# A change to a kernel

A Trainium2 kernel in raw Bass. Each change is traced through the code before it is run; then its result is given, and at the end why.

## The inputs

The reference program's inputs, by name, type and shape:

~~~text
x: float32 [256, 512]
src: int32 [8192]
dst: int32 [8192]
edge_attr_512: float32 [8192, 512]
node_vec1: float32 [256, 1]
L0_gnn_gcn_W: float32 [7, 512, 512]
L0_gnn_gcn_b: float32 [7, 512]
L0_gnn_norm_g: float32 [7, 512]
L0_gnn_norm_b: float32 [7, 512]
L0_gnn_vn_emb: float32 [512]
L0_gnn_vn_W1: float32 [6, 512, 512]
L0_gnn_vn_b1: float32 [6, 512]
L0_gnn_vn_g: float32 [6, 512]
L0_gnn_vn_beta: float32 [6, 512]
L0_gnn_vn_W2: float32 [6, 512, 512]
L0_gnn_vn_b2: float32 [6, 512]
L1_gnn_f_w1: float32 [64, 16]
L1_gnn_f_b1: float32 [16]
L1_gnn_f_w2: float32 [16, 16]
L1_gnn_f_b2: float32 [16]
L1_gnn_s1_w: float32 [4, 16, 512]
L1_gnn_s1_b: float32 [4, 512]
L1_gnn_b1_w: float32 [4, 16, 512]
L1_gnn_b1_b: float32 [4, 512]
L1_gnn_wq: float32 [4, 512, 512]
L1_gnn_bq: float32 [4, 512]
L1_gnn_wk: float32 [4, 512, 512]
L1_gnn_bk: float32 [4, 512]
L1_gnn_wv: float32 [4, 512, 512]
L1_gnn_bv: float32 [4, 512]
L1_gnn_wo: float32 [4, 512, 512]
L1_gnn_bo: float32 [4, 512]
L1_gnn_s2_w: float32 [4, 16, 512]
L1_gnn_s2_b: float32 [4, 512]
L1_gnn_b2_w: float32 [4, 16, 512]
L1_gnn_b2_b: float32 [4, 512]
L1_gnn_m_w1: float32 [4, 512, 512]
L1_gnn_m_b1: float32 [4, 512]
L1_gnn_m_w2: float32 [4, 512, 512]
L1_gnn_m_b2: float32 [4, 512]
L2_gnn_wc: float32 [512, 512]
L2_gnn_wn: float32 [512, 512]
L2_gnn_bias: float32 [512]
L3_gnn_path_coeffs: float32 [64]
L3_gnn_path_indices: int32 [64, 3]
~~~

## The kernel

This version passes the check below. Parts that the changes do not touch are left out, as marked.

~~~python
from contextlib import ExitStack
import concourse.bass as bass
import concourse.mybir as mybir
import numpy as np
F32 = mybir.dt.float32
BF16 = mybir.dt.bfloat16
I32 = mybir.dt.int32
ALU = mybir.AluOpType
ACT = mybir.ActivationFunctionType
AX = mybir.AxisListType
P = 128
N = 256
NT = N // P
D = 512
CT = D // P
E = 8192
ET = E // P
LAYERS = 7
BLOCKS = 4
HEADS = 4
DH = D // HEADS
NF = 32
NC = 16
SEGS, EXT, PATHS = 16, 32, 64
SIZES = [10, 14, 14, 14, 12]
GROUPS = len(SIZES)
TG = max(SIZES)
START = [sum(SIZES[:g]) for g in range(GROUPS + 1)]
assert START[GROUPS] == ET
RING = 4
SETS = 5
SUMMED = PATHS - 4 * SETS
SUMMED_FIRST = 16
SUMMED_PER_SET = (SUMMED - SUMMED_FIRST) // (SETS - 1)
assert SUMMED_FIRST + SUMMED_PER_SET * (SETS - 1) == SUMMED
STEPS = 2 * SUMMED
EDGE_AT = [0, 3, 0, 3, 0]
SOURCE_AT = [1, 4, 2, 1, 4]
SUM_AT = [2, 1, 4, 2, 1]
SPREAD_AT = 3
ZERO_CUT = (2, 8)
HOT = 8
FILL = 6
BY_ACT = 3
LN_EPS = 1e-5
MSG_EPS = 1e-7
AHEAD = 2
CONSTS = 18
MASKED = -1e30
TINY = 1e-30
DEN_SCALE = float(2.0 ** 40)
DEN_SHIFT = float(40 * np.log(2.0))
DEN_TINY = float(2.0 ** -60)
TWO_PI = 2 * np.pi
PI_A = 6.28125
PI_B = float(np.floor((TWO_PI - PI_A) * 2 ** 24) / 2 ** 24)
PI_C = float(TWO_PI - PI_A - PI_B)
ROUND = 12582912.0
PI_CLIP = 3.1415925
COL_A = [("norm_g", LAYERS), ("norm_b", LAYERS), ("vn_emb", 1), ("vn_g", LAYERS - 1), ("vn_beta", LAYERS - 1)]
COL_B = [("vn_b1", LAYERS - 1), ("vn_b2", LAYERS - 1), ("bq", BLOCKS), ("bk", BLOCKS), ("m_b1", BLOCKS)]
def column_table():
    at, col = {}, 0
    for name, n in COL_A + COL_B:
        at[name] = col
        col += CT * n
    return at, CT * sum(n for _, n in COL_A), CT * sum(n for _, n in COL_B)
LN_L0_LAST, LN_L1_IN, LN_BLOCK, LN_L2, LN_L3 = 7, 8, 9, 17, 18
OUT_L2, OUT_L3 = LN_L1_IN + 1, LN_L1_IN + 2
TR_L2 = LAYERS
VN_HIDDEN, VN_OUT = 6, 2
class Steps:
    def __init__(self, eng, sem):
        self.eng, self.sem, self.base, self.n = eng, sem, 0, 0
    def link(self, ins):
        self.mark(ins)
        self.await_marked()
    def mark(self, ins):
        self.n += 1
        ins.then_inc(self.sem, 1)
    def await_marked(self):
        self.eng.wait_ge(self.sem, self.base + self.n)
    def enter(self, it, per):
        self.outer, self.start, self.per = self.base, self.base + self.n, per
        self.base, self.n = it * per + self.start, 0
    def leave(self, times):
        assert self.n == self.per, self.n
        self.base, self.n = self.start, self.per * times
def gnn_stack_kernel(nc, A, out):
    COL, NCOL_A, NCOL_B = column_table()
    ctx = ExitStack()
    with ctx:
        def sb(name, shape, dt=F32):
            return ctx.enter_context(nc.sbuf_tensor(name, shape, dt))
        def sem(name):
            return ctx.enter_context(nc.semaphore(name))
        PS = ctx.enter_context(nc.psum_tensor("PS", [P, 8, 512], F32))
        def chunks(bank):
            return PS[:, bank:bank + 2, :].rearrange("p b (c n) -> p (b c) n", n=N)
        GW = TG * D
# ... lines 101 to 103 left out
        W = big[:, GW:GW + 6 * CT * D]
        wbuf = [W[:, i * CT * D:(i + 1) * CT * D].rearrange("p (c n) -> p c n", c=CT) for i in range(6)]
        R = big[:, 3 * GW:3 * GW + 10 * 1024]
        spare = big[:, 3 * GW + 10 * 1024:5 * GW]
        def region(k, n=1):
            return R[:, 1024 * k:1024 * (k + n)]
        def as_c(ap):
            return ap.rearrange("p (c n) -> p c n", c=CT)
        def as_t(ap):
            return ap.rearrange("p (t n) -> p t n", t=NT)
# ... lines 114 to 136 left out
        prod = tail[:, 0:RING * TG * EXT].rearrange("p (r j u) -> p r j u", r=RING, u=EXT)
# ... lines 138 to 142 left out
        def hotd(j):
            return hotd_xn[:, j, :] if j < 4 else hotd_more[:, j - 4, :]
        rows_all = spare[:, N:N + 3 * PATHS].bitcast(I32)
        lane = sb("lane", [P, 1])
        negcol = sb("negcol", [P, 2, SETS])
        setcoef = sb("setcoef", [P, SETS])
        place = part[SPREAD_AT].rearrange("p j d -> p (j d)")
        spread_rows = place[:, 0:SETS * D].rearrange("p (s h n) -> p s h n", s=SETS, n=N)
        set_sums = place[:, SETS * D:SETS * D + SETS * N].rearrange("p (s n) -> p s n", s=SETS)
# ... lines 152 to 156 left out
        iota_f = sb("iota_f", [P, N])
# ... lines 158 to 173 left out
        zero, ln_tiny, den_shift, one, ln_eps = (consts[:, i:i + 1] for i in range(5))
# ... lines 175 to 205 left out
        def strip(g):
            return slice(32 * g, 32 * g + NC + 1)
        b1_rows = spare[0:1, N + 256:N + 256 + (LAYERS - 1) * D]
        path = sb("path", [1, (PATHS + AHEAD) * 4], I32)
        path_raw = sb("path_raw", [1, PATHS * 3], I32)
        coef = sb("coef", [P, PATHS])
        x_in, edges_in, par_in, gb_in = map(sem, ["x_in", "edges_in", "par_in", "gb_in"])
        noise_in, path_in, path_clear = map(sem, ["noise_in", "path_in", "path_clear"])
        w_in = [sem(f"w_in{i}") for i in range(6)]
        tabw_in = [sem(f"tabw_in{i}") for i in range(2)]
        x2_in = [sem(f"x2_in{g}") for g in range(GROUPS)]
        x1_in = [sem(f"x1_in{g}") for g in range(GROUPS)]
        h_kept = sem("h_kept")
        out_done = sem("out_done")
        zeroed, consts_set, edges_f, hot_ready, src_squared, src_hot, hot_used, cnt_set, cntT_done = map(
            sem, ["zeroed", "consts_set", "edges_f", "hot_ready", "src_squared", "src_hot", "hot_used", "cnt_set",
                  "cntT_done"])
        par_turned, cols_set = map(sem, ["par_turned", "cols_set"])
        angle_set, emb_set, cond_a, cond_z, cond_e, cond_s, cond_b, cond_set = map(
            sem, ["angle_set", "emb_set", "cond_a", "cond_z", "cond_e", "cond_s", "cond_b", "cond_set"])
        st_set, ln_var, ln_est, ln_out, tr_done, yT_done = map(
            sem, ["st_set", "ln_var", "ln_est", "ln_out", "tr_done", "yT_done"])
        bias_added = sem("bias_added")
        dve_step, act_step, pool_step = sem("dve_step"), sem("act_step"), sem("pool_step")
        b1_in, hT_ready, vn_hidden, vn_var, vn_est, vn_act, vn_half, vn_set = map(
            sem, ["b1_in", "hT_ready", "vn_hidden", "vn_var", "vn_est", "vn_act", "vn_half", "vn_set"])
        m_ready, md_ready, mT_done, mdT_done, ex_ready, mex_ready, den_done, num_done, rec_est, z_ready, conv_done = map(
            sem, ["m_ready", "md_ready", "mT_done", "mdT_done", "ex_ready", "mex_ready", "den_done", "num_done",
                  "rec_est", "z_ready", "conv_done"])
        tab_done, tab_ready, y_ready, yT_ready, q_done, k_done, v_done, q_ready, k_ready, v_ready = map(
            sem, ["tab_done", "tab_ready", "y_ready", "yT_ready", "q_done", "k_done", "v_done", "q_ready", "k_ready",
                  "v_ready"])
        sc_done, smax_ready, exp_ready, p_ready, pT_done, pT_act, pT_dve, o_done, o_ready, proj_done = map(
            sem, ["sc_done", "smax_ready", "exp_ready", "p_ready", "pT_done", "pT_act", "pT_dve", "o_done", "o_ready",
                  "proj_done"])
        up_done, up_ready, down_done = map(sem, ["up_done", "up_ready", "down_done"])
        beta_done, beta_ready, alpha_done, gamma_done = map(sem, ["beta_done", "beta_ready", "alpha_done", "gamma_done"])
        h_ready, hot_squared, hotd_ready, acc_zero, path_step, tile_summed, final = map(
            sem, ["h_ready", "hot_squared", "hotd_ready", "acc_zero", "path_step", "tile_summed", "final"])
        segment_in, lanes_set, negcol_set, set_ready, set_used, place_squared, place_ready, sums_out = map(
            sem, ["segment_in", "lanes_set", "negcol_set", "set_ready", "set_used", "place_squared", "place_ready", "sums_out"])
        h_rows = nc.dram_tensor("h_rows", (N, D), F32, kind="Internal").ap()
        block = ctx.enter_context(nc.Block())
        def halves(bank):
            return PS[:, bank, :].rearrange("p (t d) -> p t d", t=NT)
        def turned_tile(bank):
            return PS[:, bank, :].rearrange("p (c n) -> p c n", c=CT)
        def bias_of(i):
            k = min(i, 3)
            return brow[:, k * D:(k + 1) * D]
        def rows(ap):
            return ap.rearrange("(c p) n -> p c n", p=P)
        def one_row(ap):
            return ap.rearrange("(a n) -> a n", a=1)
        def nodes(ap):
            return ap.rearrange("(t p) d -> p t d", p=P)
        @block.sync
        def _(sp):
            def load_w(i, weight, bias):
                sp.dma_start(wbuf[i], rows(weight)).then_inc(w_in[i], 16)
                if bias is not None:
                    sp.dma_start(bias_of(i), spread(one_row(bias))).then_inc(w_in[i], 16)
            def spread(row):
                return row.to_broadcast([P, D])
            def load_tab(i, b):
                ws, bs, wb, bb = [("s1_w", "s1_b", "b1_w", "b1_b"), ("s2_w", "s2_b", "b2_w", "b2_b")][i]
                for g in range(4):
                    weight, bias = ((ws, bs), (wb, bb))[g // 2]
                    sp.dma_start(tabw[32 * g:32 * g + NC, i, :], A["L1_gnn_" + weight][b, :, :]).then_inc(tabw_in[i], 16)
                    sp.dma_start(tabw[32 * g + NC:32 * g + NC + 1, i, :],
                                 A["L1_gnn_" + bias][bass.ds(b, 1), :]).then_inc(tabw_in[i], 16)
            sp.dma_start(src_i[:], A["src"].rearrange("(p t) -> p t", t=ET)).then_inc(edges_in, 16)
            sp.dma_start(dst_i[:], A["dst"].rearrange("(p t) -> p t", t=ET)).then_inc(edges_in, 16)
# ... lines 279 to 292 left out
            sp.dma_start(path_raw[:], A["L3_gnn_path_indices"].rearrange("(a k) c -> a (k c)", a=1)).then_inc(path_in, 16)
            sp.dma_start(coef[:], one_row(A["L3_gnn_path_coeffs"]).to_broadcast([P, PATHS])).then_inc(path_in, 16)
            load_w(0, A["L0_gnn_gcn_W"][0], A["L0_gnn_gcn_b"][0])
            load_w(1, A["L0_gnn_vn_W1"][0], None)
# ... lines 297 to 305 left out
            def edge_group(g):
                rows_of = A["edge_attr_512"].rearrange("(p t) d -> p t d", t=ET)
                sp.dma_start(part[EDGE_AT[g]][:, 0:SIZES[g], :], rows_of[:, START[g]:START[g + 1], :]).then_inc(x2_in[g], 16)
            edge_group(0)
            sp.dma_start(rows_all, A["L3_gnn_path_indices"].rearrange("(a k) c -> a (k c)", a=1).to_broadcast([P, 3 * PATHS])
                         ).then_inc(segment_in, 16)
            def conv_weights(l):
                sp.wait_ge(conv_done, l * 2)
                sp.wait_ge(bias_added, l)
                sp.dma_start(wbuf[0], rows(A["L0_gnn_gcn_W"][bass.ds(l, 1)].rearrange("a k n -> (a k) n"))).then_inc(w_in[0], 16)
                sp.dma_start(bias_of(0), spread(A["L0_gnn_gcn_b"][bass.ds(l, 1), :])).then_inc(w_in[0], 16)
            with sp.Fori(1, LAYERS - 1) as l:
                conv_weights(l)
                sp.wait_ge(vn_hidden, l)
                sp.dma_start(wbuf[1], rows(A["L0_gnn_vn_W1"][bass.ds(l, 1)].rearrange("a k n -> (a k) n"))).then_inc(w_in[1], 16)
                sp.wait_ge(vn_half, l * 2)
                sp.dma_start(wbuf[2], rows(A["L0_gnn_vn_W2"][bass.ds(l, 1)].rearrange("a k n -> (a k) n"))).then_inc(w_in[2], 16)
            conv_weights(LAYERS - 1)
            sp.wait_ge(vn_hidden, LAYERS - 1)
# ... lines 325 to 330 left out
            def w_at(name, b):
                return rows(A["L1_gnn_" + name][bass.ds(b, 1)].rearrange("a k n -> (a k) n"))
            with sp.Fori(0, BLOCKS - 1) as b:
# ... lines 334 to 341 left out
                sp.wait_ge(v_ready, b * 2 + 2)
                sp.dma_start(bias_of(5), spread(A["L1_gnn_bv"][bass.ds(b + 1, 1), :])).then_inc(w_in[5], 16)
                sp.wait_ge(tab_done, b * 8 + 8)
                load_tab(1, b + 1)
                sp.wait_ge(proj_done, b * 2 + 2)
                sp.dma_start(wbuf[0], w_at("wo", b + 1)).then_inc(w_in[0], 16)
                sp.wait_ge(bias_added, b * 2 + (LAYERS + 1))
                sp.dma_start(bias_of(0), spread(A["L1_gnn_bo"][bass.ds(b + 1, 1), :])).then_inc(w_in[0], 16)
                sp.wait_ge(up_done, b * 2 + 2)
                sp.dma_start(wbuf[1], w_at("m_w1", b + 1)).then_inc(w_in[1], 16)
                sp.wait_ge(down_done, b * 2 + 2)
                sp.dma_start(wbuf[2], w_at("m_w2", b + 1)).then_inc(w_in[2], 16)
                sp.wait_ge(bias_added, b * 2 + (LAYERS + 2))
                sp.dma_start(bias_of(2), spread(A["L1_gnn_m_b2"][bass.ds(b + 1, 1), :])).then_inc(w_in[2], 16)
            sp.wait_ge(q_done, 2 * BLOCKS)
            load_w(3, A["L2_gnn_wn"], None)
# ... lines 358 to 360 left out
            for t in range(NT):
                sp.wait_ge(h_ready, t + 1)
                sp.dma_start(nodes(h_rows)[:, t, :], h[:, t, :]).then_inc(h_kept, 16)
            edge_group(1)
            for g in range(2, GROUPS):
                sp.wait_ge(path_step, (g - 1) * STEPS)
                edge_group(g)
            sp.wait_ge(final, 1)
            sp.dma_start(nodes(out)[:, 0, :], x[:, 0, :]).then_inc(out_done, 16)
            sp.wait_ge(final, 2)
            sp.dma_start(nodes(out)[:, 1, :], x[:, 1, :]).then_inc(out_done, 16)
            sp.wait_ge(out_done, 32)
        @block.gpsimd
        def _(pool):
# ... lines 375 to 378 left out
            pool.memset(consts[:, 2:3], DEN_SHIFT).then_inc(consts_set, 1)
            pool.memset(one, 1.0).then_inc(consts_set, 1)
            pool.memset(minus_half[:], -0.5).then_inc(consts_set, 1)
            pool.memset(ln_eps, LN_EPS).then_inc(consts_set, 1)
# ... lines 383 to 395 left out
            for k in range(2):
                half = slice(NF * k, NF * (k + 1))
                pool.wait_ge(lanes_set, 4)
                pool.wait_ge(consts_set, 11 + 3 * k)
                pool.iota(freq_i[half, :], pattern=[[0, 1]], base=1, channel_multiplier=1).then_inc(consts_set, 1)
                pool.memset(freq[half, 1:2], 0.25 * k).then_inc(consts_set, 1)
                pool.memset(freq[half, 2:3], float(np.pi / 2) * k).then_inc(consts_set, 1)
            pool.wait_ge(zeroed, 1)
            pool.wait_ge(consts_set, CONSTS - 1)
# ... lines 405 to 418 left out
            link(pool.tensor_scalar(turns, emb, freq[:, 2:3], PI_CLIP, ALU.add, ALU.min))
            pool.tensor_scalar(turns, turns, -PI_CLIP, None, ALU.max).then_inc(angle_set, 1)
            def inverse_root(n):
                for t in range(NT):
                    pool.wait_ge(ln_var, n * 2 + (t + 1))
                    pool.tensor_tensor(rstd[:, t:t + 1], var[:, t:t + 1], minus_half[:, t:t + 1], ALU.pow).then_inc(ln_est, 1)
# ... lines 425 to 433 left out
            inverse_root(LN_L2)
            def zero_sums(g):
                pool.memset(part[SUM_AT[g]][:, ZERO_CUT[1]:SIZES[g], :], 0.0).then_inc(acc_zero, 1)
            def fetch_sources(g):
                for j in range(SIZES[g]):
                    tile = START[g] + j
                    pool.indirect_dma_start(out=part[SOURCE_AT[g]][:, j, :], out_offset=None, in_=h_rows,
                                            in_offset=bass.IndirectOffsetOnAxis(ap=src_i[:, tile:tile + 1], axis=0)
                                            ).then_inc(x1_in[g], 16)
# ... lines 443 to 450 left out
            for g in range(1, GROUPS):
                pool.wait_ge(path_step, g * STEPS)
                zero_sums(g)
                if g + 1 < GROUPS:
                    pool.wait_ge(tile_summed, START[g])
                    fetch_sources(g + 1)
        @block.scalar
        def _(act):
            steps = Steps(act, act_step)
            def turned(tr):
                for b in range(2):
                    act.wait_ge(tr_done, tr * 2 + (b + 1))
                    yield b
            def hot_turn(i, first):
                for k in range(HOT - BY_ACT, HOT):
                    if not first:
                        act.wait_ge(hot_used, i * HOT + (k + 1 - HOT))
                    act.activation(hot_s[:, k, :], iota_f[:], ACT.Square,
                                   bias=src_n[:, bass.ds(i * HOT + k, 1)]).then_inc(src_squared, 1)
                for k in range(HOT - BY_ACT, HOT):
                    n = k + 1 - (HOT - BY_ACT)
                    act.wait_ge(src_squared, i * BY_ACT + n)
                    act.activation(hot_s[:, k, :], hot_s[:, k, :], ACT.Relu, bias=one, scale=-1.0).then_inc(src_hot, 1)
            act.preload_act_table_set("natural_log_exp_and_others")
            act.wait_ge(consts_set, CONSTS)
# ... lines 476 to 479 left out
            act.wait_ge(angle_set, 1)
            act.activation(emb, turns, ACT.Sin, bias=zero[0:2 * NF, :]).then_inc(emb_set, 1)
            act.preload_act_table_set("natural_log_exp_and_others")
            act.wait_ge(cond_z, 1)
            act.activation(ce, cz, ACT.Exp, bias=zero[0:NC, :], scale=-1.0).then_inc(cond_e, 1)
            def layer0(l, first):
                for b in turned(l):
                    for c in (2 * b, 2 * b + 1):
                        if first:
                            act.activation(hT[:, c, :], chunks(0)[:, c, :], ACT.Relu, bias=zero).then_inc(hT_ready, 1)
                        else:
                            act.activation(hT[:, c, :], chunks(0)[:, c, :], ACT.Relu,
# ... lines 492 to 494 left out
                for b in range(2):
                    act.wait_ge(mdT_done, l * 2 + (b + 1))
                    act.activation(ex[:, :, b * N:(b + 1) * N], halves(6 + b), ACT.Exp, bias=zero).then_inc(ex_ready, 1)
                for b in range(2):
                    act.wait_ge(den_done, l * 2 + (b + 1))
                    steps.link(act.activation(rec[:, 2 * b:2 * b + 2, :], chunks(0)[:, 2 * b:2 * b + 2, :], ACT.Ln,
                                              bias=ln_tiny, scale=DEN_SCALE))
                    act.activation(rec[:, 2 * b:2 * b + 2, :], rec[:, 2 * b:2 * b + 2, :], ACT.Exp, bias=den_shift,
                                   scale=-1.0).then_inc(rec_est, 1)
            act.wait_ge(cols_set, 2)
            layer0(0, True)
            act.wait_ge(cond_b, 1)
            for g in range(4):
                act.activation(condT[32 * g:32 * g + NC, :], PS[0:NC, 7, 0:N], ACT.Identity, bias=fb[:, 1:2]).then_inc(cond_set, 1)
            with act.Fori(1, LAYERS) as l:
                steps.enter(l - 1, 2)
                layer0(l, False)
            steps.leave(LAYERS - 1)
            def table(k, t):
                for part in range(2):
                    act.wait_ge(tab_done, k * 4 + (2 * t + part + 1))
                    act.activation(tab[:, part, t, :], PS[:, 4 + 2 * part + t, :], ACT.Identity,
                                   bias=zero if part else one).then_inc(tab_ready, 1)
            def y_turned(k, bank):
                for t in range(NT):
                    act.wait_ge(yT_done, k * 2 + (t + 1))
                    for i in range(1 + t):
                        some = slice(2 * i, 2 * i + 2) if t else slice(0, CT)
                        ins = act.activation(hT[:, some, t * P:(t + 1) * P], turned_tile(bank + t)[:, some, :], ACT.Copy)
                        if t:
                            ins.then_inc(yT_ready, 1)
            def block1(b, last):
                y_turned(b * 2, 2)
                for hd in range(HEADS):
                    act.wait_ge(q_done, b * 2 + (hd // 2 + 1))
                    act.activation(qT[:, hd, :], chunks(0)[:, hd, :], ACT.Identity,
                                   bias=cols[:, bass.ds(b * CT + (COL["bq"] + hd), 1)]).then_inc(q_ready, 1)
                for t in range(NT):
                    act.wait_ge(smax_ready, b * 2 + (t + 1))
                    for hd in range(HEADS):
                        k = t * HEADS + hd
                        act.activation(prob[:, t, hd, :], prob[:, t, hd, :], ACT.Exp,
                                       bias=nmax[:, k:k + 1]).then_inc(exp_ready, 1)
                for i in range(2):
                    act.wait_ge(pT_done, b * 4 + (2 * i + 1))
                    act.activation(probT[:, 0, 2 * i:2 * i + 2, :], chunks(4)[:, 2 * i:2 * i + 2, :],
                                   ACT.Copy).then_inc(pT_act, 1)
                for i in range(2):
                    act.wait_ge(o_done, b * 2 + (i + 1))
                    act.activation(oT[:, 2 * i:2 * i + 2, :], chunks(0)[:, 2 * i:2 * i + 2, :], ACT.Copy).then_inc(o_ready, 1)
                for t in range(NT):
                    table(b * 2 + 1, t)
                y_turned(b * 2 + 1, 0)
                for c in range(CT):
                    act.wait_ge(up_done, b * 2 + (c // 2 + 1))
                    act.activation(mT[:, c, :], chunks(2)[:, c, :], ACT.Relu,
                                   bias=cols[:, bass.ds(b * CT + (COL["m_b1"] + c), 1)]).then_inc(up_ready, 1)
                if not last:
                    for t in range(NT):
                        table(b * 2 + 2, t)
            for t in range(NT):
                table(0, t)
            with act.Fori(0, BLOCKS - 1) as b:
                block1(b, False)
            block1(BLOCKS - 1, True)
            for b in turned(TR_L2):
                act.activation(hT[:, 2 * b:2 * b + 2, :], chunks(0)[:, 2 * b:2 * b + 2, :], ACT.Relu, bias=zero).then_inc(yT_ready, 1)
            for t in range(NT):
                act.wait_ge(beta_done, t + 1)
                act.activation(v[:, t, :], PS[:, 2 + t, :], ACT.Copy).then_inc(beta_ready, 1)
            def hot(g, j):
                tile = START[g] + j
                act.activation(hotd(j), iota_f[:], ACT.Square, bias=dst_n[:, tile:tile + 1]).then_inc(hot_squared, 1)
                act.wait_ge(hot_squared, tile + 1)
                act.activation(hotd(j), hotd(j), ACT.Relu, bias=one, scale=-1.0).then_inc(hotd_ready, 1)
            def zero_sums(g):
                cut = part[SUM_AT[g]][:, ZERO_CUT[0]:ZERO_CUT[1], :].rearrange("p j d -> p (j d)")
                act.activation(cut, zero.to_broadcast([P, (ZERO_CUT[1] - ZERO_CUT[0]) * D]), ACT.Copy).then_inc(acc_zero, 1)
            def place_rows():
                for s in range(SETS):
                    for half in range(2):
                        at = spread_rows[:, s, half, :]
                        act.activation(at, iota_f[:], ACT.Square, bias=negcol[:, half, s:s + 1]).then_inc(place_squared, 1)
                        act.wait_ge(place_squared, 2 * s + half + 1)
                        act.activation(at, at, ACT.Relu, bias=one, scale=-1.0).then_inc(place_ready, 1)
            act.wait_ge(h_ready, NT)
            zero_sums(0)
            for j in range(SIZES[0]):
                hot(0, j)
            for g in range(1, GROUPS):
                act.wait_ge(path_step, g * STEPS)
                zero_sums(g)
                if g == GROUPS - 1:
                    act.wait_ge(negcol_set, 1)
                    place_rows()
                for j in range(SIZES[g]):
                    act.wait_ge(tile_summed, min(START[g - 1] + j + 1, START[g]))
                    hot(g, j)
            for s in range(SETS):
                act.wait_ge(set_used, (GROUPS - 1) * SETS + s + 1)
                act.activation(set_sums[:, s, :], PS[:, 2 + s, 0:N], ACT.Copy,
                               scale=setcoef[:, s:s + 1]).then_inc(sums_out, 1)
        @block.tensor
        def _(pe):
            def mm(o, lhsT, rhs, start, stop):
                return pe.matmul(o, lhsT, rhs, start=start, stop=stop)
            with pe.Fori(0, ET // HOT) as i:
                for k in range(HOT):
                    pe.wait_ge(hot_ready, i * (2 * HOT - BY_ACT) + (k + 1 + min(k + 1, HOT - BY_ACT)))
                    if k >= HOT - BY_ACT:
                        pe.wait_ge(src_hot, i * BY_ACT + (k + 1 - (HOT - BY_ACT)))
                    for s in range(NT):
                        ins = pe.matmul(PS[:, 2 + s, 0:N], hot_s[:, k, s * P:(s + 1) * P], hot_d[:, k, :],
                                        start=False, stop=True, skip_group_check=True)
                    ins.then_inc(hot_used, 1)
            pe.wait_ge(consts_set, CONSTS)
            pe.wait_ge(par_in, 16 * (len(COL_A) + len(COL_B)))
            pe.transpose(PS[:, 0, 0:NCOL_A], par_a, ident[0:NCOL_A, 0:NCOL_A]).then_inc(par_turned, 1)
            pe.transpose(PS[:, 1, 0:NCOL_B], par_b, ident[0:NCOL_B, 0:NCOL_B]).then_inc(par_turned, 1)
            pe.wait_ge(cnt_set, NT)
            for s in range(NT):
                for t in range(NT):
                    ins = pe.transpose(PS[:, 4 + t, s * P:(s + 1) * P], cnt[:, s, t * P:(t + 1) * P], ident[:])
            ins.then_inc(cntT_done, 1)
            pe.wait_ge(noise_in, 16 * 5)
            pe.wait_ge(emb_set, 1)
            mm(PS[0:NC, 6, 0:N], fw1[:], emb, True, True).then_inc(cond_a, 1)
            def turn(tr, ready, value):
                for t in range(NT):
                    pe.wait_ge(ready, value + (t + 1))
                    for c in range(CT):
                        ins = pe.transpose(chunks(0)[:, c, t * P:(t + 1) * P], xn[:, t, c * P:(c + 1) * P], ident[:])
                        if t == NT - 1 and c % 2:
                            ins.then_inc(tr_done, 1)
            def dense(bank, inT, i, done, ready, value):
                for t in range(NT):
                    for c in range(CT):
                        if t == 0 and c % 2 == 0 and ready is not None:
                            pe.wait_ge(ready, value + (c // 2 + 1))
                        ins = mm(PS[:, bank + t, :], inT[:, c, t * P:(t + 1) * P], wbuf[i][:, c, :], c == 0, c == CT - 1)
                    ins.then_inc(done, 1)
            def dense_T(bank, i, inT, done, ready, value):
                for o in range(CT):
                    for c in range(CT):
                        if o == 0 and c % 2 == 0 and ready is not None:
                            pe.wait_ge(ready, value + (c // 2 + 1))
                        ins = mm(chunks(bank)[:, o, :], wbuf[i][:, c, o * P:(o + 1) * P], inT[:, c, :], c == 0, c == CT - 1)
                    if o % 2:
                        ins.then_inc(done, 1)
            def layer0(l, first):
                def column(col, c):
                    return col[:, c:c + 1].to_broadcast([P, P])
# ... lines 647 to 698 left out
            def table(i, b, t):
                pe.wait_ge(tabw_in[i], b * 128 + 128)
                for part in range(2):
                    j = 2 * part + t
                    mm(PS[:, 4 + j, :], condT[strip(j), t * P:(t + 1) * P], tabw[strip(j), i, :], True, True).then_inc(tab_done, 1)
            def keep_busy(bank, n):
                for _ in range(n):
                    mm(PS[:, bank, 0:N], ident[:], iota_f[:], True, True)
            def turn_y(k, bank):
                for t in range(NT):
                    pe.wait_ge(y_ready, k * 2 + (t + 1))
                    for c in range(CT):
                        ins = pe.transpose(turned_tile(bank + t)[:, c, :], xn[:, t, c * P:(c + 1) * P], ident[:])
                    ins.then_inc(yT_done, 1)
                    if t == 0:
                        keep_busy(bank + 1, FILL)
            def block1(b, last):
                turn_y(b * 2, 2)
                pe.wait_ge(w_in[3], b * 16 + 16)
# ... lines 718 to 779 left out
            def add_tile(g, j):
                for t in range(NT):
                    ins = pe.matmul(PS[:, t, :], hotd(j)[:, t * P:(t + 1) * P], part[SUM_AT[g]][:, j, :],
                                    start=False, stop=True, skip_group_check=True)
                ins.then_inc(tile_summed, 1)
            def sum_group(g):
                pe.wait_ge(path_step, (g + 1) * STEPS)
                for j in range(SIZES[g]):
                    add_tile(g, j)
            def sum_set(g, s):
                n = g * SETS + s
                pe.wait_ge(set_ready, n + 1)
                for j in range(SIZES[g]):
                    pe.wait_ge(hotd_ready, START[g] + j + 1)
                    ins = pe.matmul(PS[:, 2 + s, 0:N], prods[n % 2][:, j, :], hotd(j),
                                    start=False, stop=True, skip_group_check=True)
                ins.then_inc(set_used, 1)
            def spread_set(s):
                pe.wait_ge(place_ready, 2 * SETS)
                pe.wait_ge(sums_out, s + 1)
                for t in range(NT):
                    pe.matmul(PS[:, t, :], set_sums[:, s, t * P:(t + 1) * P],
                              spread_rows[:, s, :, :].rearrange("p h n -> p (h n)"),
                              start=False, stop=True, skip_group_check=True)
            for g in range(GROUPS):
                if g:
                    sum_group(g - 1)
                for s in range(SETS):
                    sum_set(g, s)
                    if g == GROUPS - 1 and s:
                        spread_set(s - 1)
            spread_set(SETS - 1)
            sum_group(GROUPS - 1)
        @block.vector
        def _(dve):
            steps = Steps(dve, dve_step)
            link = steps.link
            carried = []
            def carry():
                carried.append(0)
                dve.memset(idle[0:1, len(carried):len(carried) + 1], 0.0)
            def stats(t, inp):
                return dve.bn_stats(st[:, t, :], inp[:, t, :])
            def aggregate(n, t):
                dve.wait_ge(st_set, n * 2 + (t + 1))
                carry()
                link(dve.bn_aggr(mv[:, t, :], st[:, t, :]))
                dve.tensor_scalar(var[:, t:t + 1], mv[:, t, 1:2], LN_EPS, None, ALU.add).then_inc(ln_var, 1)
            def take_stats(inp):
                for t in range(NT):
                    stats(t, inp).then_inc(st_set, 1)
            def layer_norm(n, inp):
                for t in range(NT):
                    aggregate(n, t)
                for t in range(NT):
                    dve.wait_ge(ln_est, n * 2 + (t + 1))
                    dve.tensor_scalar(xn[:, t, :], inp[:, t, :], mv[:, t, 0:1], rstd[:, t:t + 1],
                                      ALU.subtract, ALU.mult).then_inc(ln_out, 1)
            def residual(t, bank, done, value, to):
                dve.wait_ge(done, value + (t + 1))
                link(dve.tensor_tensor(to[:, t, :], PS[:, bank + t, :], to[:, t, :], ALU.add))
                stats(t, to).then_inc(st_set, 1)
            def add_bias(i, to):
                for t in range(NT):
                    ins = dve.tensor_tensor(to[:, t, :], to[:, t, :], bias_of(i), ALU.add)
                ins.then_inc(bias_added, 1)
# ... lines 846 to 848 left out
            dve.tensor_copy(dst_f[:], dst_i[:]).then_inc(edges_f, 1)
            dve.tensor_scalar(dst_n[:], dst_i[:], -1.0, None, ALU.mult).then_inc(edges_f, 1)
            dve.tensor_scalar(src_n[:], src_i[:], -1.0, None, ALU.mult).then_inc(edges_f, 1)
            dve.memset(PS[:, 2:4, :], 0.0).then_inc(edges_f, 1)
            dve.wait_ge(edges_f, 5)
            dve.wait_ge(consts_set, CONSTS)
            def hot(tile, k):
                if k < HOT - BY_ACT:
                    dve.tensor_scalar(hot_s[:, k, :], iota_b[:], src_f[:, bass.ds(tile, 1)], None, ALU.is_equal).then_inc(hot_ready, 1)
                dve.tensor_scalar(hot_d[:, k, :], iota_b[:], dst_f[:, bass.ds(tile, 1)], None, ALU.is_equal).then_inc(hot_ready, 1)
            for k in range(HOT):
                hot(k, k)
# ... lines 861 to 889 left out
            link(ins)
            dve.tensor_scalar(negcol[:, 1, :], negcol[:, 0, :], float(N), None, ALU.add).then_inc(negcol_set, 1)
            table = path[0:1, :].rearrange("a (r k) -> a r k", k=4)
            raw = path_raw[0:1, :].rearrange("a (r k) -> a r k", k=3)
            dve.tensor_scalar(table[:, 0:PATHS, 0:2], raw[:, :, 0:2], EXT, None, ALU.mult)
            link(dve.tensor_scalar(table[:, AHEAD:, 2:3], raw[:, :, 2:3], EXT, None, ALU.mult))
            def own_columns(bank, into, first, n):
                for k in range(n):
                    c = first + k
                    ins = dve.tensor_tensor_reduce(out=scrap[:, c, :], in0=PS[:, bank, k * P:(k + 1) * P], in1=ident[:],
                                                   scale=1.0, scalar=0.0, op0=ALU.mult, op1=ALU.add, accum_out=into[:, c:c + 1])
                return ins
            dve.wait_ge(cond_a, 1)
            dve.tensor_scalar(cz, PS[0:NC, 6, 0:N], fb[:, 0:1], None, ALU.add).then_inc(cond_z, 1)
            def layer0(l, first):
                layer_norm(l, x if first else h)
                dve.wait_ge(hT_ready, l * CT + CT)
                def par(name, at=0, n=CT):
                    return cols[:, bass.ds(l * CT + (COL[name] - CT + at), n)]
                dve.tensor_reduce(hmax[:], hT[:], AX.X, ALU.max)
# ... lines 910 to 912 left out
                else:
# ... lines 914 to 922 left out
                    link(dve.scalar_tensor_tensor(out=vhid[:], in0=vcen[:], scalar=vvar[:, 1:2], in1=par("vn_beta"),
                                                  op0=ALU.mult, op1=ALU.add))
                    dve.tensor_scalar(vhid[:], vhid[:], 0.0, None, ALU.max).then_inc(vn_act, 1)
                for b in range(2):
                    two = slice(2 * b, 2 * b + 2)
# ... lines 928 to 944 left out
                for b in range(2):
                    half = slice(b * N, (b + 1) * N)
                    dve.wait_ge(mT_done, l * 2 + (b + 1))
                    dve.wait_ge(ex_ready, l * 2 + (b + 1))
                    dve.tensor_tensor(mex[:, :, half], halves(4 + b), ex[:, :, half], ALU.mult).then_inc(mex_ready, 1)
                for b in range(2):
                    two = slice(2 * b, 2 * b + 2)
# ... lines 952 to 958 left out
                if first:
# ... lines 960 to 962 left out
                    link(dve.reciprocal(ce, ce))
                    dve.tensor_tensor(cz, cz, ce, ALU.mult).then_inc(cond_s, 1)
                    dve.wait_ge(w_in[0], 32)
                    for t in range(NT):
# ... lines 967 to 998 left out
            def cond_norm(k, t):
                aggregate(k + LN_BLOCK, t)
                dve.wait_ge(tab_ready, k * 4 + (2 * t + 1))
                link(dve.scalar_tensor_tensor(out=xn[:, t, :], in0=h[:, t, :], scalar=mv[:, t, 0:1],
                                              in1=tab[:, 0, t, :], op0=ALU.subtract, op1=ALU.mult))
                dve.wait_ge(ln_est, (k + LN_BLOCK) * 2 + (t + 1))
                dve.wait_ge(tab_ready, k * 4 + (2 * t + 2))
                dve.scalar_tensor_tensor(out=xn[:, t, :], in0=xn[:, t, :], scalar=rstd[:, t:t + 1],
                                         in1=tab[:, 1, t, :], op0=ALU.mult, op1=ALU.add).then_inc(y_ready, 1)
            def block1(b, last):
                dve.wait_ge(w_in[0], b * 32 + (LAYERS + 1) * 32)
                carry()
# ... lines 1011 to 1015 left out
                for t in range(NT):
# ... lines 1017 to 1025 left out
                    four = slice(t * HEADS, (t + 1) * HEADS)
                    dve.tensor_scalar(nmax[:, four], smax[:, four], -1.0, None, ALU.mult).then_inc(smax_ready, 1)
                for t in range(NT):
                    four = slice(t * HEADS, (t + 1) * HEADS)
# ... lines 1030 to 1038 left out
                    for hd in range(HEADS):
                        k = t * HEADS + hd
                        dve.tensor_scalar(prob[:, t, hd, :], prob[:, t, hd, :], rden[:, k:k + 1], None,
                                          ALU.mult).then_inc(p_ready, 1)
                    if t == 0:
                        dve.wait_ge(w_in[5], b * 32 + 32)
# ... lines 1045 to 1075 left out
            for t in range(NT):
                dve.wait_ge(alpha_done, t + 1)
                ins = dve.tensor_tensor(x[:, t, :], PS[:, 4 + t, :], x[:, t, :], ALU.add)
            link(ins)
            for t in range(NT):
                dve.wait_ge(gamma_done, t + 1)
                link(dve.scalar_tensor_tensor(out=x[:, t, :], in0=PS[:, 6 + t, :], scalar=outrec[:, t:t + 1],
                                              in1=x[:, t, :], op0=ALU.mult, op1=ALU.add))
                stats(t, x).then_inc(st_set, 1)
            layer_norm(LN_L3, x)
            dve.wait_ge(ln_out, OUT_L3 * 2 + 2)
            for t in range(NT):
                dve.tensor_scalar(h[:, t, :], xn[:, t, :], 0.0, None, ALU.max).then_inc(h_ready, 1)
            dve.memset(PS[:, 0:NT, :], 0.0)
            dve.memset(PS[:, 2:2 + SETS, 0:N], 0.0)
            regs = [[dve.alloc_register(f"path{u}_{k}") for k in range(4)] for u in range(RING)]
            for g in range(GROUPS):
                dve.wait_ge(x2_in[g], 16)
                dve.wait_ge(x1_in[g], 16 * SIZES[g])
                n = SIZES[g]
                xs, xe, sums = (part[at[g]][:, 0:n, :] for at in (SOURCE_AT, EDGE_AT, SUM_AT))
                def load_rows(row, n_rows):
                    dve.load([r for four in regs[0:n_rows] for r in four], path[0:1, row * 4:(row + n_rows) * 4])
                    return [[dve.snap(r, min_val=0, max_val=(SEGS - 1) * EXT) for r in four[0:3]] for four in regs[0:n_rows]]
                def add_product(row, i3):
                    o = sums[:, :, bass.ds(i3, EXT)]
                    dve.tensor_tensor(o, o, prod[:, row % RING, 0:n, :], ALU.add)._wait_ge(
                        path_step, g * STEPS + 2 * row + 1).then_inc(path_step, 1)
                def summed_rows(lo, hi):
                    for first in range(lo, hi, 4):
                        rows_at = load_rows(first, min(4, hi - first))
                        for row, (i1, i2, i3) in enumerate(rows_at, first):
                            if row >= AHEAD:
                                add_product(row - AHEAD, i3)
                            if row < SUMMED:
                                dve.scalar_tensor_tensor(
                                    out=prod[:, row % RING, 0:n, :], in0=xs[:, :, bass.ds(i1, EXT)],
                                    scalar=coef[:, row:row + 1], in1=xe[:, :, bass.ds(i2, EXT)],
                                    op0=ALU.mult, op1=ALU.mult).then_inc(path_step, 1)
                def set_rows(s):
                    if g * SETS + s >= 2:
                        dve.wait_ge(set_used, g * SETS + s - 1)
                    for q, (i1, i2, _) in enumerate(load_rows(SUMMED + 4 * s, 4)):
                        ins = dve.tensor_tensor(prods[(g * SETS + s) % 2][:, 0:n, q * EXT:(q + 1) * EXT],
                                                xs[:, :, bass.ds(i1, EXT)], xe[:, :, bass.ds(i2, EXT)], ALU.mult)
                    ins.then_inc(set_ready, 1)
                set_rows(0)
                dve.memset(part[SUM_AT[g]][:, 0:ZERO_CUT[0], :], 0.0).then_inc(acc_zero, 1)
                summed_rows(0, AHEAD)
                dve.wait_ge(acc_zero, (g + 1) * 3)
                summed_rows(AHEAD, SUMMED_FIRST)
                for s in range(1, SETS):
                    set_rows(s)
                    summed_rows(SUMMED_FIRST + SUMMED_PER_SET * (s - 1), SUMMED_FIRST + SUMMED_PER_SET * s)
                summed_rows(SUMMED, SUMMED + AHEAD)
            for t in range(NT):
                dve.wait_ge(tile_summed, ET)
                dve.tensor_tensor(x[:, t, :], PS[:, t, :], x[:, t, :], ALU.add).then_inc(final, 1)
_OUTS = [((N, D), "float32")]
def kernel(**inputs):
    import numpy as _np
    import concourse.bacc as _bacc
    from concourse import mybir as _mybir
    from concourse.bass_utils import run_bass_kernel_spmd as _run
    nc = _bacc.Bacc("TRN2", target_bir_lowering=False, num_devices=1)
    arrays, args = {}, {}
    for name in inputs:
        a = _np.ascontiguousarray(inputs[name])
        arrays[f"in_{name}_dram"] = a
        args[name] = nc.dram_tensor(f"in_{name}_dram", a.shape, _mybir.dt.from_np(a.dtype), kind="ExternalInput").ap()
    shape, dtype = _OUTS[0]
    out = nc.dram_tensor("out_0_dram", shape, _mybir.dt.from_np(_np.dtype(dtype)), kind="ExternalOutput").ap()
    gnn_stack_kernel(nc, args, out)
    r = _run(nc, [arrays], core_ids=[0])
    return r.results[0]["out_0_dram"]
~~~

## The check

Each version is built for the chip and then run in the instruction-level simulator with its race detector on. The run must end, and the outputs must be finite and agree with the reference within bounds. A version can fail by a data race, a semaphore race, a deadlock, NaN or inf, wrong values, a read of memory that it has not written, or a refusal by the build. The simulator fills memory that was never written with NaN and refuses most reads of bytes that still belong to an earlier tile. The race detector takes semaphore waits and drains, with what follows from them, as order. Queue order serves between TensorE's matmuls and transposes, except in the row-tile case below; on another engine it does not order a compute instruction's write after an earlier compute instruction's read, whatever the distance. It also counts as data races, when nothing orders them, two engines on one PSUM bank and 32-partition quadrant, reads included; two matmuls from different row tiles of one tiling mode into one bank and quadrant; and two Pool instructions in which different Q7 cores both read or both write the same 16 partitions, the cores being counted from each operand's start partition. A wait on an engine's compute instruction covers its earlier compute instructions. Most reads of SBUF or PSUM bytes last written under another tensor's name are refused, padding included.

## Change 1, to the kernel above

~~~diff
--- before.py
+++ after.py
@@ -34,6 +34,8 @@
 SUMMED_PER_SET = (SUMMED - SUMMED_FIRST) // (SETS - 1)
 assert SUMMED_FIRST + SUMMED_PER_SET * (SETS - 1) == SUMMED
 STEPS = 2 * SUMMED
+SUM_OUT_AFTER = (34, 35, 38, 41)
+assert len(SUM_OUT_AFTER) == SETS - 1
 EDGE_AT = [0, 3, 0, 3, 0]
 SOURCE_AT = [1, 4, 2, 1, 4]
 SUM_AT = [2, 1, 4, 2, 1]
@@ -44,7 +46,7 @@
 BY_ACT = 3
 LN_EPS = 1e-5
 MSG_EPS = 1e-7
-AHEAD = 2
+AHEAD = 3
 CONSTS = 18
 MASKED = -1e30
 TINY = 1e-30
@@ -240,8 +242,8 @@
                   "proj_done"])
         up_done, up_ready, down_done = map(sem, ["up_done", "up_ready", "down_done"])
         beta_done, beta_ready, alpha_done, gamma_done = map(sem, ["beta_done", "beta_ready", "alpha_done", "gamma_done"])
-        h_ready, hot_squared, hotd_ready, acc_zero, path_step, tile_summed, final = map(
-            sem, ["h_ready", "hot_squared", "hotd_ready", "acc_zero", "path_step", "tile_summed", "final"])
+        h_ready, hot_squared, hotd_ready, acc_zero, path_step, scaled, tile_summed, final = map(
+            sem, ["h_ready", "hot_squared", "hotd_ready", "acc_zero", "path_step", "scaled", "tile_summed", "final"])
         segment_in, lanes_set, negcol_set, set_ready, set_used, place_squared, place_ready, sums_out = map(
             sem, ["segment_in", "lanes_set", "negcol_set", "set_ready", "set_used", "place_squared", "place_ready", "sums_out"])
         h_rows = nc.dram_tensor("h_rows", (N, D), F32, kind="Internal").ap()
@@ -570,30 +572,44 @@
             def zero_sums(g):
                 cut = part[SUM_AT[g]][:, ZERO_CUT[0]:ZERO_CUT[1], :].rearrange("p j d -> p (j d)")
                 act.activation(cut, zero.to_broadcast([P, (ZERO_CUT[1] - ZERO_CUT[0]) * D]), ACT.Copy).then_inc(acc_zero, 1)
-            def place_rows():
-                for s in range(SETS):
-                    for half in range(2):
-                        at = spread_rows[:, s, half, :]
-                        act.activation(at, iota_f[:], ACT.Square, bias=negcol[:, half, s:s + 1]).then_inc(place_squared, 1)
-                        act.wait_ge(place_squared, 2 * s + half + 1)
-                        act.activation(at, at, ACT.Relu, bias=one, scale=-1.0).then_inc(place_ready, 1)
+            def place_row(i):
+                s, half = divmod(i, 2)
+                at = spread_rows[:, s, half, :]
+                act.activation(at, iota_f[:], ACT.Square, bias=negcol[:, half, s:s + 1]).then_inc(place_squared, 1)
+                act.wait_ge(place_squared, i + 1)
+                act.activation(at, at, ACT.Relu, bias=one, scale=-1.0).then_inc(place_ready, 1)
+            def scale_row(g, row):
+                act.wait_ge(path_step, g * STEPS + row + 1 + max(0, row - AHEAD + 1))
+                at = prod[:, row % RING, 0:SIZES[g], :]
+                act.activation(at, at, ACT.Copy, scale=coef[:, row:row + 1]).then_inc(scaled, 1)
+            def sum_out(s):
+                act.wait_ge(set_used, (GROUPS - 1) * SETS + s + 1)
+                act.activation(set_sums[:, s, :], PS[:, 2 + s, 0:N], ACT.Copy,
+                               scale=setcoef[:, s:s + 1]).then_inc(sums_out, 1)
+            def built_by(row):
+                return 2 * row // 3 + sum(2 for s in range(1, SETS) if row > SUMMED_FIRST + SUMMED_PER_SET * (s - 1))
             act.wait_ge(h_ready, NT)
             zero_sums(0)
             for j in range(SIZES[0]):
                 hot(0, j)
-            for g in range(1, GROUPS):
-                act.wait_ge(path_step, g * STEPS)
-                zero_sums(g)
-                if g == GROUPS - 1:
+            for g in range(GROUPS):
+                last = g == GROUPS - 1
+                if g:
+                    act.wait_ge(path_step, g * STEPS)
+                    zero_sums(g)
+                if last:
                     act.wait_ge(negcol_set, 1)
-                    place_rows()
-                for j in range(SIZES[g]):
-                    act.wait_ge(tile_summed, min(START[g - 1] + j + 1, START[g]))
-                    hot(g, j)
-            for s in range(SETS):
-                act.wait_ge(set_used, (GROUPS - 1) * SETS + s + 1)
-                act.activation(set_sums[:, s, :], PS[:, 2 + s, 0:N], ACT.Copy,
-                               scale=setcoef[:, s:s + 1]).then_inc(sums_out, 1)
+                for row in range(SUMMED):
+                    scale_row(g, row)
+                    for i in range(built_by(row), built_by(row + 1)):
+                        if g and i < SIZES[g]:
+                            act.wait_ge(tile_summed, min(START[g - 1] + i + 1, START[g]))
+                            hot(g, i)
+                        if last and SIZES[g] <= i < SIZES[g] + 2 * SETS:
+                            place_row(i - SIZES[g])
+                    if last and row in SUM_OUT_AFTER:
+                        sum_out(SUM_OUT_AFTER.index(row))
+            sum_out(SETS - 1)
         @block.tensor
         def _(pe):
             def mm(o, lhsT, rhs, start, stop):
@@ -806,8 +822,10 @@
                     sum_group(g - 1)
                 for s in range(SETS):
                     sum_set(g, s)
-                    if g == GROUPS - 1 and s:
-                        spread_set(s - 1)
+                    if g == GROUPS - 1 and s == SETS - 2:
+                        for early in range(SETS - 2):
+                            spread_set(early)
+            spread_set(SETS - 2)
             spread_set(SETS - 1)
             sum_group(GROUPS - 1)
         @block.vector
@@ -1100,18 +1118,21 @@
                 def add_product(row, i3):
                     o = sums[:, :, bass.ds(i3, EXT)]
                     dve.tensor_tensor(o, o, prod[:, row % RING, 0:n, :], ALU.add)._wait_ge(
-                        path_step, g * STEPS + 2 * row + 1).then_inc(path_step, 1)
+                        path_step, g * STEPS + min(2 * row + AHEAD - 1, SUMMED + row)).then_inc(path_step, 1)
                 def summed_rows(lo, hi):
                     for first in range(lo, hi, 4):
                         rows_at = load_rows(first, min(4, hi - first))
                         for row, (i1, i2, i3) in enumerate(rows_at, first):
+                            if row == AHEAD:
+                                dve.wait_ge(acc_zero, (g + 1) * 3)
                             if row >= AHEAD:
                                 add_product(row - AHEAD, i3)
                             if row < SUMMED:
-                                dve.scalar_tensor_tensor(
-                                    out=prod[:, row % RING, 0:n, :], in0=xs[:, :, bass.ds(i1, EXT)],
-                                    scalar=coef[:, row:row + 1], in1=xe[:, :, bass.ds(i2, EXT)],
-                                    op0=ALU.mult, op1=ALU.mult).then_inc(path_step, 1)
+                                ins = dve.tensor_tensor(prod[:, row % RING, 0:n, :], xs[:, :, bass.ds(i1, EXT)],
+                                                        xe[:, :, bass.ds(i2, EXT)], ALU.mult)
+                                if row >= AHEAD - 1:
+                                    ins._wait_ge(scaled, g * SUMMED + row - (AHEAD - 2))
+                                ins.then_inc(path_step, 1)
                 def set_rows(s):
                     if g * SETS + s >= 2:
                         dve.wait_ge(set_used, g * SETS + s - 1)
@@ -1121,12 +1142,11 @@
                     ins.then_inc(set_ready, 1)
                 set_rows(0)
                 dve.memset(part[SUM_AT[g]][:, 0:ZERO_CUT[0], :], 0.0).then_inc(acc_zero, 1)
-                summed_rows(0, AHEAD)
-                dve.wait_ge(acc_zero, (g + 1) * 3)
-                summed_rows(AHEAD, SUMMED_FIRST)
+                summed_rows(0, SUMMED_FIRST)
                 for s in range(1, SETS):
                     set_rows(s)
                     summed_rows(SUMMED_FIRST + SUMMED_PER_SET * (s - 1), SUMMED_FIRST + SUMMED_PER_SET * s)
+                dve.wait_ge(scaled, (g + 1) * SUMMED)
                 summed_rows(SUMMED, SUMMED + AHEAD)
             for t in range(NT):
                 dve.wait_ge(tile_summed, ET)
~~~

### Trace

1. The diff in order.
 - Constants: `SUM_OUT_AFTER = (34, 35, 38, 41)` is new, and `AHEAD` goes from 2 to 3. This resizes `path` and the `i3` column shift, and moves the adds one row later.
 - Semaphores: `scaled` is new.
 - ScalarE: `place_rows` becomes `place_row(i)`. `scale_row` multiplies a `prod` slot in place by `coef`. `sum_out` reads PSUM banks 2 to 6. `built_by` spreads `hot` and `place_row` over the rows.
 - TensorE: `spread_set` 0 to 2 runs after `sum_set(4, 3)`, and the other two after `sum_set(4, 4)`.
 - VectorE: `add_product` has a new wait value, the product becomes an unscaled `tensor_tensor` waiting on `scaled`, the `acc_zero` wait moves inside `summed_rows`, and a `scaled` wait precedes the tail.

2. Table sizes. `SUMMED` is 44, `STEPS` 88, `SUMMED_PER_SET` 7. `path` has (64+3)*4 = 268 words. `table[:, AHEAD:, 2:3]` covers rows 3 to 66, 64 rows, matching `raw`. Row r thus carries `i3` of path r-3, which `add_product(row - AHEAD, i3)` wants. The tail loads rows 44 to 46 and uses `i3` of paths 41 to 43. The initial clear of `path` lies in left-out lines; `i3` of rows 0 to 2 is loaded but never used as an address. The growth is 16 bytes.

3. `path_step` within a group. P0, P1, P2 give 1, 2, 3. Row 3 gives A0 = 4 and P3 = 5. For r at least 3, A(r-3) = 2r-2 and P(r) = 2r-1. Row 43 gives A40 = 84 and P43 = 85; the tail gives A41, A42, A43 = 86, 87, 88. The total is `STEPS`, so every `g * STEPS` wait keeps its meaning.

4. Does `scale_row` wait for its product? Its value is row+1+max(0, row-2): 1, 2, 3 for rows 0 to 2, 5 for row 3, 39 for row 20, 85 for row 43. Each is exactly P(row). Only VectorE increments `path_step`, so no other engine's increment can meet the wait.

5. Does an add read a slot before it is scaled? A(k) has no wait on `scaled`. P(k+2), ahead of it in the same queue, waits `scaled` >= g*44 + k+1, which covers scalings 0 to k. The Trainium skill gives the VectorE queue as strict FIFO, so A(k) cannot start before an instruction held at its semaphore wait. A0 follows P2 (wait 1), A20 follows P22 (wait 21), A40 follows P42 (wait 41). A41 follows P43 (wait 42). A42 and A43 need 43 and 44, which `dve.wait_ge(scaled, (g + 1) * SUMMED)` supplies. The read is ordered.

6. The accumulations may overlap at any `i3`, so A(k) needs A(k-1) complete, not merely issued. A(k) waits min(2k+2, 44+k). For k=1 that is 4 = A0; for k=20, 42 = A19; for k=41, min(84, 85) = 84 = A40; for k=42, min(86, 86) = 86 = A41; for k=43, min(88, 87) = 87 = A42. All exact. A0 has the `acc_zero` wait at `row == AHEAD`, met once per group inside `summed_rows(0, 16)`, with three increments per group from VectorE, ScalarE and Pool.

7. Is ring reuse safe with four slots and the longer distance? P(r) overwrites the slot read by A(r-4), which has value 2r-4. The preceding A(r-3) waits 2(r-3)+2 = 2r-4. At r=4, A1 waits 4 = A0; at r=43, A40 waits 82 = A39. Scaling r-4 is covered by `scaled` >= r-1. Between groups, slots 0 to 2 were last read by A40, A41, A42 (84, 86, 87), and A43 waited 87. Slot 3 was read by A43 = 88, and P3 of the next group follows its A0, which waits (g+1)*88 + 2. Closed on both sides of the boundary.

8. New operands. `coef[:, row:row + 1]` was filled by DMA. The old vector instruction read it in the passing kernel, and ScalarE now reaches it after a VectorE product through `path_step`; the VectorE wait on `path_in` is in left-out lines. Copy with a [P,1] scale is already used for `setcoef`. The Trainium skill (ScalarE: Activation LUTs) says scale may be a per-partition pointer and that copy is in every table set. The slot is SBUF float32 and is read and written by one elementwise instruction over an identical pattern. The new `tensor_tensor` has two float32 SBUF inputs starting at partition 0.

9. Can `scaled` deadlock? P(r) waits for scaling r-2, which needs P(r-2), already issued. In group 0 the ten `hot(0, j)` come first and need no group products. In later groups `zero_sums` precedes the first scaling and needs only `path_step` g*88, and the previous group's tail needs nothing from ScalarE beyond its 44 scalings.

10. Can spreading `hot` over rows starve TensorE? `set_rows(2)` waits `set_used` g*5+1, so `sum_set(g, 0)` must have every `hotd` tile. It comes after row 22 is issued. `built_by(18)` = 12+2 = 14, so all 14 tiles are issued after scaling row 17, five rows earlier. In group 4 the 12 tiles are also done by row 17. `hot(g, i)` waits on `tile_summed` up to START[g], which `sum_group(g - 1)` gives before any `sum_set(g, *)`. The cap min(START[g-1]+i+1, START[g]) keeps the slot unwritten until its reader has finished. No cycle appears here.

11. Placement rows in group 4 use i = 12 to 21. `built_by(27)` = 18+4 = 22, so all ten are issued after row 26. `built_by` is monotone from 0 and its ranges abut, so no i is skipped. `place_squared` waits i+1 with i from 0 to 9, and `place_ready` reaches 10 = 2*SETS. The buffer is part[3], last read as edges by group 3 and released by `path_step` 352.

12. Does the new `spread_set` place form a cycle? `spread_set(2)` needs `sums_out` 3, issued after scaling row 38. P38 lies behind `set_rows(4)`, which waits `set_used` 23, meaning `sum_set(4, 2)`, before the spreads. `sum_out(3)` after row 41 waits `set_used` 24, `sum_set(4, 3)`, also before the spreads. `sum_set(4, 4)` follows spreads 0 to 2 and needs `set_ready` 25, already given by `set_rows(4)`. `sum_out(4)` waits 25, then spreads 3 and 4 run. The chain ends.

13. PSUM banks. `sum_out(s)` reads bank 2+s after the last write to it; TensorE then writes only later set banks or banks 0 and 1. All spreads precede `sum_group(4)`, so the final VectorE reads after `tile_summed` 64 see them. `skip_group_check` accumulation is only reordered in time.

14. VectorE clears `part[SUM_AT[g]][:, 0:2]` over memory the previous group used as sources: P43 = 85 read it last, and A43 waited 87 before the memset. Edge and source reloads still wait on complete groups.

15. Weighing: no printed line leaves an access open. The riskiest new access is A(k) reading a slot rewritten by ScalarE with no `scaled` wait of its own; `ins._wait_ge(scaled, g * SUMMED + row - (AHEAD - 2))` on P(k+2) closes it, with the full wait before the tail. The remaining doubt is the unprinted clear of `path`. The forecast is a pass.

Verdict before the run: it passes the check (chance of passing: 90 in 100).

### Result

The version passed the check. It also gave the right result on a Trainium2 chip.

## Why change 1 passed

A near version deadlocked:

~~~text
DeadlockException: Deadlock detected!
simulate(): machine quiescent with 22 timeline(s) still parked — deadlock:
  core 0 I-1196: parked on SemWait { wait: SyncWait { sync_type: semaphore, id: 206, ant_name: Some("path_step"), wait_mode: sem_ge_imm, wait_value: Some(133), wait_reg: None }, receive_overhead_ns: 8 }
  core 0 I-224: parked on SemWait { wait: SyncWait { sync_type: semaphore, id: 206, ant_name: Some("path_step"), wait_mode: sem_ge_imm, wait_value: Some(176), wait_reg: None }, receive_overhead_ns: 0 }
[cut]
~~~

From that version to this one:

~~~diff
--- before.py
+++ after.py
@@ -588,5 +588,5 @@
                                scale=setcoef[:, s:s + 1]).then_inc(sums_out, 1)
             def built_by(row):
-                return row // 2 + sum(2 for s in range(1, SETS) if row > SUMMED_FIRST + SUMMED_PER_SET * (s - 1))
+                return 2 * row // 3 + sum(2 for s in range(1, SETS) if row > SUMMED_FIRST + SUMMED_PER_SET * (s - 1))
             act.wait_ge(h_ready, NT)
             zero_sums(0)
~~~

The spread of `hot` over the rows could most easily have closed a cycle. VectorE issues P22, then `set_rows(2)` waits `set_used` at g*5+1. That needs `sum_set(g, 0)`, which waits `hotd_ready` for every tile of the group. ScalarE cannot pass `scale_row(g, 23)` until P23, which VectorE issues only after that wait. So all tiles must be built by the end of row 22, that is `built_by(23)` must reach the group's size.

The near version used `row // 2`: `built_by(23)` = 11 + 2 = 13, while group 1 has 14 tiles. The message shows `path_step` parked at 133 = 88 + 45, which is exactly `scale_row(1, 23)`. The unprinted parked wait is likely TensorE's on `hotd_ready` for tile 13, with VectorE behind it at `set_used` 6. The wait for 176 = 2*88 is a victim: the next stage on SP or Pool.

This version's `2 * row // 3` gives `built_by(18)` = 12 + 2 = 14, so the last tile follows row 17. Group 0 builds its tiles before any scaling, and group 4 has only 12. The deciding rule, that an in-order engine must not park, before the work its waiter needs, on a wait that is met only behind that waiter's own wait, follows from the code's waits; the message confirms the stop. The chip run also gave the right result.

The trace in hindsight. Step 10 decided it: it placed `set_rows(2)` after row 22, saw that `sum_set(g, 0)` needs every tile, and counted `built_by(18)` = 14, five rows ahead of the point where the near version stopped. Step 15 instead named the add after scaling as the riskiest access; that is closed by the `scaled` wait, and the near version's run shows that the tile schedule was the narrow place. Steps 2 and 8 rested on left-out lines for the clear of `path` and the VectorE wait on `path_in`; the result settles both doubts for this version.

To carry over. When work that another engine needs is interleaved into a loop whose trips wait on a third party, count how much of it has been issued at the trip where that party itself blocks, for the largest group, and compare with what the waiter needs.
